# A change to a kernel

A Trainium2 kernel in raw Bass. Each change is traced through the code before it is run; then its result is given, and at the end why.

## The inputs

From the reference program:

~~~python
kernel_name = 'mk_conv_preact_d4_conv_nchw1024_r2_3c9fa2'
~~~

The reference program's inputs, by name, type and shape:

~~~text
x: float32 [8, 512, 32, 32]
L0_conv_conv_w: float32 [512, 537]
L0_conv_conv_b: float32 [512]
L1_conv_in_proj_w: float32 [1536, 512]
L1_conv_in_proj_b: float32 [1536]
L1_conv_dw_w: float32 [512, 1, 3]
L1_conv_dw_b: float32 [512]
L1_conv_dbc_w: float32 [34, 512]
L1_conv_dbc_b: float32 [34]
L1_conv_A_log: float32 [2, 8]
L1_conv_Dparam: float32 [2]
L1_conv_mobius: float32 [2, 4]
L1_conv_out_proj_w: float32 [512, 512]
L1_conv_out_proj_b: float32 [512]
L2_conv_weight: float32 [512, 512]
L2_conv_bias: float32 [512, 1]
L3_conv_weight: float32 [512, 512]
L3_conv_bias: float32 [512, 1]
~~~

## The kernel

This version passes the check below. Parts that the changes do not touch are left out, as marked.

~~~python
from contextlib import ExitStack
import numpy as np
import concourse.bass as bass
from concourse import mybir
F32, F16, I32 = mybir.dt.float32, mybir.dt.float16, mybir.dt.int32
ALU, ACT, AX = mybir.AluOpType, mybir.ActivationFunctionType, mybir.AxisListType
P = 128
B, C, H, W = 8, 512, 32, 32
N = H * W
KC = C // P
HALF = 512
NT = N // P
S, HEADS = 8, 2
# ... lines 14 to 18 left out
TAPS = 25
ROWS_T = P // W
WIN = 2 * P
PITCH = WIN + 4
EPS = 1e-5
REACH = 2 * W + 2
# ... lines 25 to 71 left out
def build(nc, d):
    at, packed = constants()
    with ExitStack() as ctx:
# ... lines 75 to 78 left out
        w_hi = {"L0": sb("w0_hi", [P, KC, C], F16), "in": sb("win_hi", [P, KC, 3 * C], F16),
                "L2": sb("w2_hi", [P, KC, C], F16), "L3": sb("w3_hi", [P, KC, C], F16)}
        w_lo = {"L0": sb("w0_lo", [P, KC, C], F16), "in": sb("win_lo", [P, KC, 3 * C], F16),
                "L2": sb("w2_lo", [P, KC, C], F16), "L3": sb("w3_lo", [P, KC, C], F16)}
# ... lines 83 to 89 left out
        ident, upto, after, same8, after8 = map(const, ("ident", "upto", "after", "same8", "after8"))
        x = sb("x", [P, KC, N])
        x_next = sb("x_next", [P, KC, N])
# ... lines 93 to 117 left out
        norm_row = sb("norm_row", [NT, P])[:, :]
        zero_pad = sb("zero_pad", [2, REACH])[:, :]
        def pair(t):
            v = t[:, 0:KC * N].bitcast(F16).rearrange("p (a k n) -> p a k n", a=2, k=KC)
            return v[:, 0], v[:, 1]
        even_hi, even_lo = pair(even)
        odd_hi, odd_lo = pair(odd)
        conv_in = even[:, 0:KC * (N + 2)].rearrange("p (b n) -> p b n", b=KC)
        conv_out = res[:, 2:4, :]
        yscan = even[:, 0:KC * N].rearrange("p (h c d) -> p h c d", h=HEADS, c=NT)
# ... lines 128 to 130 left out
        gram = rows[:, 0:NT * PITCH].rearrange("p (t w) -> p t w", t=NT)
        near = rows[:, NT * PITCH:NT * (PITCH + 2 * REACH + 1)].rearrange("p (t j) -> p t j", t=NT)
        near_shifts = bass.AP(near.tensor, near.offset, [list(near.ap[0]), [2 * REACH + 1, NT], [W, 5], [1, 5]])
        factors = rows[:, NT * (PITCH + 2 * REACH + 1):NT * (PITCH + 2 * REACH + 1) + 2 * NT * TAPS] \
            .rearrange("p (a t k) -> p a t k", a=2, t=NT)
        corr_tok = work2[:, 3 * HALF:3 * HALF + NT * TAPS].rearrange("p (t k) -> p t k", t=NT)
        corr3 = work[:, N:N + NT * 96].rearrange("p (t a k) -> p t a k", t=NT, a=3)
        xn = x_next[:, :, :].rearrange("p k n -> p (k n)")
        pfac, qfac, pT, qT = (xn[:, a * N:(a + 1) * N] for a in range(4))
        mmat = work[:, 0:N]
        diag = work[:, N:2 * N]
        normed = work[:, :].rearrange("p (b n) -> p b n", b=4)
        tmp = work2[:, 0:3 * HALF].rearrange("p (b n) -> p b n", b=3)
        hst = work2[:, :].rearrange("p (c d) -> p c d", c=7)
        bdbc_sb = sb("bdbc_sb", [P, HEADS * J])
# ... lines 146 to 157 stand in the diff
        d_scan = [nc.dram_tensor(f"d_scan{h}", (N, ROW), F32, kind="Internal").ap() for h in range(HEADS)]
        d_score = nc.dram_tensor("d_score", (P, HEADS * NT), F32, kind="Internal").ap()
        d_y = [nc.dram_tensor(f"d_y{h}", (N, DH), F32, kind="Internal").ap() for h in range(HEADS)]
        B0, BIN, BCONV, BOUT, BL2, BL3, TAP, WMAX, SCL, INV = 0, 4, 16, 20, 24, 28, 32, 44, 48, 52
        WI = {"L0": 0, "in": 1, "L2": 2, "L3": 3}
        names = """w_in_L0 w_in_in w_in_L2 w_in_L3 w_hi_L0 w_hi_in w_hi_L2 w_hi_L3 w_lo_L0 w_lo_in w_lo_rest
# ... lines 164 to 170 stand in the diff
            yt_mm y_gate y_res silu2 half_in""".split()
        s = {n: sem(n) for n in names}
        per = dict(x_in=16 * KC, x_out=16 * KC, gn_raw=36, first_raw=12, first_stat=4, first_sum=1, first_step=4, first_rstd=1, first_bias=1,
# ... lines 174 to 181 stand in the diff
                   fac_8=5 * HEADS, fac_diag=HEADS, fac_tp=4 * HEADS, fac_ptq=4 * HEADS, mm_m=2 * HEADS,
                   m_ev=2 * HEADS, dh_mm=4 * HEADS, h_st=7 * HEADS, y_mm=4 * HEADS, y_ev=4 * HEADS,
                   y_out0=16, y_out1=16, y_in0=16 * NT, y_in1=16 * NT, yt_mm=KC, y_gate=2 * KC, y_res=2 * KC, silu2=8)
        CMP_STEPS = 3 * NT + 2 * NT - 2 + 1
        SCORES = 5 + 2 * 14
        primed = {"x_out": 16}
        def wait(eng, name, i, n):
            if n or name in primed:
# ... lines 190 to 201 stand in the diff
            eng.tensor_tensor(x[:, o, c], src[:, o, c], tmp[:, u % 3, :], ALU.add).then_inc(s[added(u)[0]], 1)
        def split_n(g, n):
            return 8 * g + n + 1
        def in_unit_at(q):
# ... lines 206 to 208 left out
        wsrc = {"L0": (d["w0t"], C), "in": (d["wint"], 3 * C), "L2": (d["w2t"], C), "L3": (d["w3t"], C)}
        flat = lambda t: t[:, :, :].rearrange("p k n -> p (k n)")
        stage = {"L0": flat(x)[:, 0:KC * C], "L2": flat(res)[:, KC * C:2 * KC * C], "L3": odd[:, 0:KC * C]}
        in_stage = [flat(gate)[:, 0:3 * C], flat(gate)[:, 3 * C:6 * C], flat(res)[:, 0:3 * C], flat(x)[:, 5 * C:8 * C]]
        wchunks = {}
        for name in ("L0", "L2", "L3"):
# ... lines 215 to 217 left out
        score_rows = (odd[:, KC * C:KC * C + HEADS * N], xn[:, 0:HEADS * N])
        cmp_room = (rows[:, 0:N + 2 * P], xn[:, HEADS * N:(HEADS + 1) * N + 2 * P])
# ... lines 220 to 225 left out
        def _(eng):
            def weights(name):
                src, n = wsrc[name]
                for k, v in wchunks[name]:
                    eng.dma_start(v, src[k * P:(k + 1) * P, :]).then_inc(s["w_in_" + name], 16)
            weights("L0")
            eng.wait_ge(s["pad_zero"], 1)
            eng.dma_start(bass.AP(d_norm.tensor, d_norm.offset, [[N + REACH, 2], [1, REACH]]), zero_pad).then_inc(s["pad_out"], 16)
            eng.wait_ge(s["pad_out"], 16)
# ... lines 235 to 237 left out
            for k in range(KC):
                eng.dma_start(x_next[:, k, :], d["x"][0, k * P:(k + 1) * P, :]).then_inc(s["x_in"], 16)
            weights("in")
            weights("L2")
            weights("L3")
            eng.dma_start(w_dbc[:, :, :], d["wdbct"].rearrange("(k p) o -> p k o", p=P)).then_inc(s["par_in"], 16)
            eng.dma_start(w_out[:, :, :], d["woutt"].rearrange("(k p) o -> p k o", p=P)).then_inc(s["par_in"], 16)
# ... lines 245 to 265 stand in the diff
                    eng.dma_start(rows4[:, h], d_scan[h].rearrange("(c p) r -> p c r", p=P)).then_inc(s[f"scanrows{h}"], 16)
                for h in range(HEADS):
                    wait(eng, "y_ev", i, 4 * (h + 1))
                    eng.dma_start(d_y[h].rearrange("(c p) r -> p c r", p=P), yscan[:, h]).then_inc(s[f"y_out{h}"], 16)
                if not last:
                    wait(eng, "y_mm", i, 4 * HEADS)
                    for k in range(KC):
                        eng.dma_start(x_next[:, k, :], d["x"][bass.ds(i + 1, 1), k * P:(k + 1) * P, :].rearrange("a p n -> (a p) n")).then_inc(s["x_in"], 16)
                for k in range(KC):
                    wait(eng, added(28 + k)[0], i, added(28 + k)[1])
                    eng.dma_start(d["out"][bass.ds(i, 1), k * P:(k + 1) * P, :].rearrange("a p n -> (a p) n"), x[:, k, :]).then_inc(s["x_out"], 16)
# ... lines 277 to 280 left out
            eng.wait_ge(s["x_out"], B * per["x_out"] + primed["x_out"])
        @block.gpsimd
        def _(eng):
            eng.sem_inc(s["x_out"], primed["x_out"])
            eng.memset(corr_stage, 0.0).then_inc(s["w_corrz"], 1)
            eng.memset(zero_pad, 0.0).then_inc(s["pad_zero"], 1)
# ... lines 287 to 296 left out
            def image(i, last):
                first = isinstance(i, int) and i == 0
                eng.memset(gram[:, :, 0:2], 0.0).then_inc(s["gram_pad"], 1)
                eng.memset(gram[:, :, 2 + WIN:PITCH], 0.0).then_inc(s["gram_pad"], 1)
                eng.memset(gram[:, 0, 2:2 + 64], 0.0).then_inc(s["gram_pad"], 1)
                eng.memset(gram[:, NT - 1, 2 + WIN - 64:2 + WIN], 0.0).then_inc(s["gram_pad"], 1)
                wait(eng, "gn_split", i, 8)
                eng.nop(nofuse=True)
                eng.memset(corr3[:, :, :, TAPS:], 0.0).then_inc(s["gram_pad"], 1)
                wait(eng, "norm_max", i, 1)
                eng.tensor_tensor(square[:, 1, :], square[:, 0, :], minus_half.broadcast_to([P, NT]), ALU.pow).then_inc(s["norm_pow"], 1)
                if first:
# ... lines 309 to 316 stand in the diff
                eng.memset(conv_in[:, :, 0:N + 2:N + 1], 0.0).then_inc(s["conv_pad"], 1)
                wait(eng, "row_ready", i, 1)
                wait(eng, "tok_ev", i, KC)
                eng.nop(nofuse=True)
                for h in range(HEADS):
                    if first:
                        eng.wait_ge(s["p_rank"], h + 1)
                        eng.nop(nofuse=True)
                    for t in range(NT):
                        eng.indirect_dma_start(d_scan[h], bass.IndirectOffsetOnAxis(ap=rank[:, h, t:t + 1], axis=0),
# ... lines 327 to 334 left out
                def gather(h):
# ... lines 336 to 338 left out
                    for t in range(NT):
                        eng.indirect_dma_start(ytok[h][:, t, :], None, d_y[h],
                                               bass.IndirectOffsetOnAxis(ap=rank[:, h, t:t + 1], axis=0)).then_inc(s[f"y_in{h}"], 16)
# ... lines 342 to 345 left out
                for u in range(8, 12):
                    add(eng, i, u, x, 32)
# ... lines 348 to 360 left out
        def _(eng):
# ... lines 362 to 377 left out
            scale = lambda name: par[:, SCL + WI[name]:SCL + WI[name] + 1]
            eng.wait_ge(s["w_scl"], 4)
            for k, v in wchunks["L0"]:
                act(w_hi["L0"][:, k, :], v, ACT.Copy, scale=scale("L0")).then_inc(s["w_hi_L0"], 1)
            for r in range(3):
                act(w_corr[32 * r:32 * r + 32, :], corr_stage[32 * r:32 * r + 32, :], ACT.Copy, scale=par[32 * r:32 * r + 32, SCL:SCL + 1]).then_inc(s["w_hi_L0"], 1)
            eng.wait_ge(s["score_out"], 16)
            eng.dma_start(score_rows[0], d_score.rearrange("p q -> (p q)").unsqueeze(0).broadcast_to([P, HEADS * N])).then_inc(s["score_in"], 16)
# ... lines 386 to 390 left out
            def hi(i, g, n, src):
# ... lines 392 to 401 left out
                if g == 3 and n == 0:
                    wait(eng, "gemm_done", i, 32)
                stat = st if g else st_next
                act(dst[:, k, c], src[:, k, c], ACT.Identity, bias=stat[:, k, 5:6], scale=stat[:, k, 4:5]).then_inc(s["gn_hi"], 1)
            def evac_res(i, u, base, bias, inv, func):
                half, o = divmod(u % 8, KC)
                wait(eng, "gemm_done", i, base + u % 8 + 1)
                if u >= 3:
                    wait(eng, added(u - 3)[0], i, added(u - 3)[1])
                bank = bank_of[base + u % 8]
                act(tmp[:, u % 3, :], ps[bank][:, :], func, bias=par[:, bias + o:bias + o + 1],
                    scale=inv).then_inc(s["gemm_evac"], 1)
            def inv(name):
                return par[:, INV + WI[name]:INV + WI[name] + 1]
            def evac_unit(i, q):
                part, half, o = in_unit_at(q)
                wait(eng, "gemm_done", i, 8 + q + 1)
# ... lines 419 to 424 left out
                act(dst, ps[bank_of[8 + q]][:, :], ACT.Silu, bias=par[:, col:col + 1], scale=inv("in")).then_inc(s["gemm_evac"], 1)
                if part == 1:
                    wait(eng, "gemm_evac", i, 8 + q + 1)
                    act(dst, dst, ACT.Silu).then_inc(s["silu2"], 1)
            for n in range(2 * KC):
                hi(0, 0, n, x_next)
            def late_weights():
                eng.wait_ge(s["w_scl"], 8)
                for n, (k, v) in enumerate(wchunks["in"]):
                    act(v, v, ACT.Copy, scale=scale("in")).then_inc(s["w_sc_in"], 1)
                    eng.wait_ge(s["w_sc_in"], n + 1)
                    act(w_hi["in"][:, k, :], v, ACT.Copy).then_inc(s["w_hi_in"], 1)
# ... lines 437 to 444 stand in the diff
                for n in range(3, 8):
# ... lines 446 to 457 stand in the diff
                    if q >= 5:
                        conv_silu(i, q - 5)
                fill = iter(range(8, 24))
# ... lines 461 to 471 left out
                act(sm[:, 4, :], sm[:, 3, :], ACT.Exp, scale=-1.0).then_inc(s["sp_act"], 1)
# ... lines 473 to 476 left out
                for h in range(HEADS):
                    wait(eng, "fac_mm", i, 2 * h + 2)
                    act(gam[32 * h:32 * h + 8, :], ps[7][32 * h:32 * h + 8, 320:328], ACT.Exp,
                        scale=par[32 * h:32 * h + 8, 60:61]).then_inc(s["fac_gam"], 1)
# ... lines 481 to 484 left out
                    for half in range(2):
                        wait(eng, "fac_tp", i, 4 * h + half + 1)
                        act(pT[:, half * HALF:(half + 1) * HALF], ps[3 + half][:, :], ACT.Copy,
                            scale=const("keep")[:, h:h + 1]).then_inc(s["fac_ptq"], 1)
                    for half in range(2):
                        wait(eng, "fac_tp", i, 4 * h + half + 3)
                        act(qT[:, half * HALF:(half + 1) * HALF], ps[5 + half][:, :], ACT.Copy).then_inc(s["fac_ptq"], 1)
                    filler(1 + h)
                    for j in range(4):
                        wait(eng, "y_mm", i, 4 * h + j + 1)
                        act(yscan[:, h, 2 * j:2 * j + 2, :], ps[3 + j % 2][:, :].rearrange("p (c d) -> p c d", c=2),
                            ACT.Copy).then_inc(s["y_ev"], 1)
                evacs(i, 8, 32, BOUT, 1.0, ACT.Silu)
                evacs(i, 16, 40, BL2, inv("L2"), ACT.Identity)
                for u in range(8):
                    evac_res(i, 24 + u, 48, BL3, inv("L3"), ACT.Identity)
                    if not last and 3 <= u < 7:
                        if u == 3:
                            wait(eng, "gemm_done", i, 48)
# ... lines 504 to 510 stand in the diff
            def tok_evac(i, k):
                wait(eng, "tok_mm", i, k + 1)
                for half in range(2):
                    ins = act(rows4[:, k // 2, 4 * half:4 * half + 4, (k % 2) * P:(k % 2) * P + P],
                              ps[tok_banks[k % 2][half]][:, :].rearrange("p (t c) -> p t c", t=4), ACT.Copy)
# ... lines 516 to 521 left out
        def _(eng):
# ... lines 523 to 570 left out
            def maxima(name, views, col):
                eng.wait_ge(s["w_in_" + name], 16 * len(views) if name != "L0" else 16 * (KC + 3))
# ... lines 573 to 575 left out
            def scales(first, n, rnd):
                eng.wait_ge(s["w_maxt"], rnd + 1)
                eng.tensor_reduce(par[0:n, 62:63], ps[7][0:n, 0:P], AX.X, ALU.max).then_inc(s["w_maxr"], 1)
# ... lines 579 to 583 left out
                eng.tensor_copy(par[:, SCL + first:SCL + first + n], ps[7][:, 0:n]).then_inc(s["w_scl"], 1)
# ... lines 585 to 587 left out
                TS(invs, scl, float(14 << 23), float(-(13 << 23)), ALU.max, ALU.add).then_inc(s["w_scl"], 1)
                eng.wait_ge(s["w_scl"], 4 * rnd + 3)
                TS(scl, invs, -1.0, float(254 << 23), ALU.mult, ALU.add).then_inc(s["w_scl"], 1)
# ... lines 591 to 598 left out
            for n, (k, v) in enumerate(wchunks["L0"]):
                eng.wait_ge(s["w_hi_L0"], n + 1)
                low("L0", k, v).then_inc(s["w_lo_L0"], 1)
# ... lines 602 to 606 left out
            def gn_stats(i, g, k, half, src):
                b, _, raw, _ = stats_of(g)
                if g == 0:
                    eng.wait_ge(s["x_in"], (i + 1) * per["x_in"])
# ... lines 611 to 613 left out
                eng.bn_stats(b[:, k, half, :], src[:, k, half * HALF:(half + 1) * HALF]).then_inc(s[raw], 1)
            def gn_a(i, g, k, src):
# ... lines 616 to 622 left out
                STT(st[:, k, 1:2], st[:, k, 0:1], st[:, k, 0:1], st[:, k, 1:2],
                    ALU.mult, ALU.add).then_inc(s["gn_stat" if g else "first_stat"], 1)
            def gn_b(i, g, k):
                q = 4 * (g - 1) + k
                wait(eng, "gn_sum", i, q + 1)
# ... lines 628 to 632 left out
                TS(st[:, k, 3:4], st[:, k, 2:3], -1.0, EPS, ALU.mult, ALU.add).then_inc(s["gn_var"], 1)
            def gn_c(i, g, n, src):
# ... lines 635 to 643 left out
                if half == 1:
                    wait(eng, "gn_split", i, split_n(g, n - 4))
                TS(normed[:, n % 4, :], src[:, k, half * HALF:(half + 1) * HALF], st[:, k, 4:5], st[:, k, 5:6],
                   ALU.mult, ALU.add).then_inc(s["gn_norm"], 1)
            def gn_d(i, g, n):
# ... lines 649 to 653 left out
                TT(los[:, k, c], normed[:, n % 4, :], his[:, k, c], ALU.subtract).then_inc(s["gn_split"], 1)
            def second_halves(i, g, src):
                gn_c(i, g, 4, src)
                for n in range(5, 8):
# ... lines 658 to 668 stand in the diff
                        gn_b(i, g, k - 1)
                    add(eng, i, 8 * stg + 4 + k, src, base)
                    if k:
                        gn_c(i, g, k - 1, x)
                    gn_a(i, g, k, x)
                    if k:
                        gn_d(i, g, k - 1)
                gn_b(i, g, 3)
                gn_c(i, g, 3, x)
                gn_d(i, g, 3)
                if between:
                    between()
                second_halves(i, g, x)
            def first_stats(i):
                for k in range(KC):
                    gn_stats(i, 0, k, 0, x_next)
            def first_moments(i):
                for k in range(KC):
                    gn_a(i, 0, k, x_next)
            def first_variance(i):
                mean, second, square, var = (st_next[:, :, j] for j in range(4))
                wait(eng, "first_sum", i, 1)
                eng.tensor_copy(st_next[:, :, 0:2], first_ps.rearrange("p (k a) -> p k a", k=KC)).then_inc(s["first_step"], 1)
                wait(eng, "first_step", i, 1)
                TT(square, mean, mean, ALU.mult).then_inc(s["first_step"], 1)
                wait(eng, "first_step", i, 2)
                TT(square, second, square, ALU.subtract).then_inc(s["first_step"], 1)
                wait(eng, "first_step", i, 3)
                TS(var, square, EPS, None, ALU.add).then_inc(s["first_step"], 1)
            def first_norm(i):
                wait(eng, "first_rstd", i, 1)
                STT(st_next[:, :, 5], st_next[:, :, 0], -1.0, st_next[:, :, 4], ALU.mult, ALU.mult).then_inc(s["first_bias"], 1)
                gn_c(i, 0, 0, x_next)
# ... lines 702 to 729 left out
            def count_ranks(h):
# ... lines 731 to 738 left out
                for t in range(NT):
# ... lines 740 to 753 left out
                    STT(cmp_tile[:, 1, :], tile, own, cmp_tile[:, 0, :], ALU.is_lt, ALU.add).then_inc(s["p_count"], 1)
                    c += 1
                    eng.wait_ge(s["p_count"], c)
                    eng.tensor_reduce(counts[:, 2, q:q + 1], cmp_tile[:, 1, :], AX.X, ALU.add).then_inc(s["p_count"], 1)
# ... lines 758 to 760 left out
                eng.tensor_reduce(own, counts[:, :, NT * h:NT * h + NT].rearrange("p a q -> p q a"), AX.X, ALU.add).then_inc(s["p_count"], 1)
# ... lines 762 to 764 left out
            def image(i, last):
                first = isinstance(i, int) and i == 0
                def diagonal_of(t):
                    wait(eng, "gram_ev", i, t + 1)
                    eng.tensor_tensor_reduce(work[:, t * P:(t + 1) * P], gram[:, t, 2 + 64:2 + 64 + P], ident, 1.0, 0.0,
                                             ALU.mult, ALU.add, square[:, 0, t:t + 1]).then_inc(s["gram_d"], 1)
                for t in range(NT):
                    a, z = (64 if t == 0 else 0), (WIN - 64 if t == NT - 1 else WIN)
                    wait(eng, "gram_mm", i, (t | 1) + 1)
                    eng.tensor_copy(gram[:, t, 2 + a:2 + z], gram_ps(t)[:, a:z]).then_inc(s["gram_ev"], 1)
# ... lines 775 to 777 left out
                wait(eng, "gram_d", i, NT)
                TS(square[:, 0, :], square[:, 0, :], 1e-24, None, ALU.max).then_inc(s["norm_max"], 1)
                wait(eng, "norm_t", i, 1)
                eng.tensor_copy(norm_row, ps[7][0:NT, 0:P]).then_inc(s["norm_row"], 1)
                if first:
                    late_scales()
                    late_lows()
                wait(eng, "norm_in", i, 16)
                TT(factors[:, 0].rearrange("p t (r c) -> p t r c", r=5),
                   near_shifts,
                   const("inside").rearrange("p (t r c) -> p t r c", t=NT, r=5), ALU.mult).then_inc(s["norm_m"], 1)
                wait(eng, "norm_m", i, 1)
                TT(factors[:, 1], factors[:, 0], near[:, :, REACH:REACH + 1].broadcast_to([P, NT, TAPS]),
                   ALU.mult).then_inc(s["norm_m"], 1)
                wait(eng, "norm_m", i, 2)
                wait(eng, "gram_in", i, 16 * NT)
                TT(corr3[:, :, :, 0:TAPS], corr_tok.unsqueeze(2).broadcast_to([P, NT, 3, TAPS]),
                   factors[:, 1].unsqueeze(2).broadcast_to([P, NT, 3, TAPS]), ALU.mult).then_inc(s["corr_msk"], 1)
                for half in range(2):
                    wait(eng, "corr_cp", i, half + 1)
                    c = slice(half * HALF, (half + 1) * HALF)
# ... lines 799 to 804 stand in the diff
                    wait(eng, "conv_pad", i, 1)
                    if k >= 2:
                        wait(eng, "tok_mm", i, k - 1)
                    src, dst = conv_in[:, k, :], conv_out[:, k % 2, :]
                    w = [par[:, TAP + 3 * k + j:TAP + 3 * k + j + 1] for j in range(3)]
                    TS(dst, src[:, 1:N + 1], w[1], par[:, BCONV + k:BCONV + k + 1], ALU.mult, ALU.add).then_inc(s["conv_mac"], 1)
                    wait(eng, "conv_mac", i, 3 * k + 1)
                    STT(dst, src[:, 0:N], w[0], dst, ALU.mult, ALU.add).then_inc(s["conv_mac"], 1)
                    wait(eng, "conv_mac", i, 3 * k + 2)
                    STT(dst, src[:, 2:N + 2], w[2], dst, ALU.mult, ALU.add).then_inc(s["conv_mac"], 1)
                wait(eng, "dbc_mm", i, 1)
                dbc = rows4[:, :, :, DH:ROW]
                for h in range(HEADS):
                    ins = TT(rows4[:, h, :, DH:ROW], ps[0][:, 0:NT * HEADS * J].rearrange("p (t h j) -> p h t j", t=NT, h=HEADS)[:, h],
                             bdbc_sb[:, h * J:(h + 1) * J].unsqueeze(1).broadcast_to([P, NT, J]), ALU.add)
# ... lines 820 to 825 left out
                TS(v(5), v(4), 1.0, None, ALU.add).then_inc(s["sp_dve"], 1)
                wait(eng, "sp_dve", i, 2)
                TS(v(7), v(5), -1.0, None, ALU.add).then_inc(s["sp_dve"], 1)
# ... lines 829 to 832 left out
                TT(v(7), v(7), v(3), ALU.add).then_inc(s["sp_dve"], 1)
                TT(v(6), v(6), v(3), ALU.add).then_inc(s["sp_dve"], 1)
# ... lines 835 to 840 left out
                STT(z, z, 0.0, v(6), ALU.max, ALU.add).then_inc(s["sp_dve"], 1)
# ... lines 842 to 845 left out
                ins.then_inc(s["row_ready"], 1)
                if first:
                    count_ranks(1)
# ... lines 849 to 854 stand in the diff
                    for half in range(2):
                        c = slice(half * HALF, (half + 1) * HALF)
                        TT(gate[:, k, c], ps[yt_banks[k][half]][:, :], gate[:, k, c], ALU.mult).then_inc(s["y_gate"], 1)
                        wait(eng, "y_gate", i, 2 * k + half + 1)
                        TT(gate[:, k, c], gate[:, k, c], res[:, k, c], ALU.add).then_inc(s["y_res"], 1)
                if last:
# ... lines 861 to 868 stand in the diff
                dt, wgt, cst_c = r[:, :, DH], r[:, :, DH + 1:DH + 1 + S], r[:, :, DH + 1 + S:ROW]
                wait(eng, f"scanrows{h}", i, 16)
                wait(eng, "fac_mm", i, 2 * h)
# ... lines 872 to 884 left out
                for n, (dst, lo, cols) in enumerate(((pfac, 0, P), (qfac, P, P), (arg8[:, :, :].rearrange("p a s -> p (a s)"), 2 * P, 64))):
                    TT(dst.rearrange("p (c s) -> p c s", s=S), ps[7][:, lo:lo + cols].unsqueeze(2).broadcast_to([P, cols, S]),
# ... lines 887 to 895 left out
                TT(arg8[:, :, :], ps[0][:, :].rearrange("p (a s) -> p a s", s=S), arg8[:, :, :], ALU.mult).then_inc(s["fac_8"], 1)
# ... lines 897 to 900 left out
                eng.tensor_reduce(md8[:, :], arg8[:, :, :], AX.X, ALU.add).then_inc(s["fac_8"], 1)
# ... lines 902 to 905 left out
                TT(m8, m8, deq8[:, h, :].unsqueeze(1).broadcast_to([P, NT, T8]), ALU.add).then_inc(s["fac_8"], 1)
                hp = slice(32 * h, 32 * h + 8)
                for c in range(NT - 1):
# ... lines 909 to 912 left out
                    else:
                        wait(eng, "h_st", i, 7 * h + c)
                        STT(hst[hp, c, :], hst[hp, c - 1, :], gam[hp, c:c + 1], inc, ALU.mult, ALU.add).then_inc(s["h_st"], 1)
                wait(eng, "fac_diag", i, h + 1)
                for half in range(2):
                    wait(eng, "mm_m", i, 2 * h + half + 1)
                    c = slice(half * HALF, (half + 1) * HALF)
                    TT(mmat[:, c], ps[3 + half][:, :], diag[:, c], ALU.add).then_inc(s["m_ev"], 1)
# ... lines 921 to 925 left out
        def _(eng):
# ... lines 927 to 929 left out
            def exchange(rnd, n):
                eng.wait_ge(s["w_maxc"], rnd + 1)
                eng.transpose(ps[7][0:n, 0:P], par[:, WMAX:WMAX + n], ident).then_inc(s["w_maxt"], 1)
                eng.wait_ge(s["w_maxr"], 2 * rnd + 2)
                mm(ps[7][:, 0:n], const("ones")[0:n, :], par[0:n, WMAX:WMAX + n], True, True).then_inc(s["w_maxb"], 1)
            exchange(0, 1)
            eng.wait_ge(s["w_scl"], 1)
            def gn_sum(i, g, k):
                wait(eng, "gn_stat", i, 4 * (g - 1) + k + 1)
                if k:
                    wait(eng, "gn_got", i, 4 * (g - 1) + k)
                if g == 2 and k == 0:
                    wait(eng, "gemm_evac", i, 36)
                mm(gn_ps, const("group_mean"), st[:, k, 0:2], True, True).then_inc(s["gn_sum"], 1)
# ... lines 944 to 946 left out
            def passes(wname, his, los, o, half, k, bank, start, stop):
# ... lines 948 to 950 left out
                for n, (w, v) in enumerate(a):
                    ins = mm(ps[bank][:, :], w[:, k, oc], v[:, k, c], start and n == 0, stop and n == 2)
                return ins
            def behind(i, g, base, ready, part, others=None):
                for k in range(KC):
                    ready(k)
                    for u in range(4):
                        if k == 0:
                            wait(eng, "gemm_evac", i, bank_free[base + u])
# ... lines 960 to 968 stand in the diff
            first_sum(0)
            def image(i, last):
                first = isinstance(i, int) and i == 0
                wait(eng, "gn_split", i, 8)
                for t in range(NT):
                    a, z = (64 if t == 0 else 0), (WIN - 64 if t == NT - 1 else WIN)
                    tok, win = slice(t * P, (t + 1) * P), slice(t * P - 64 + a, t * P - 64 + z)
                    for k in range(KC):
                        for n, (l, r) in enumerate(((even_hi, even_hi), (even_hi, even_lo), (even_lo, even_hi))):
                            ins = mm(gram_ps(t)[:, a:z], l[:, k, tok], r[:, k, win], k == 0 and n == 0, k == KC - 1 and n == 2)
                    ins.then_inc(s["gram_mm"], 1)
                eng.wait_ge(s["w_lo_L0"], KC + 1)
                def main(u, chunks=range(KC)):
                    half, o = divmod(u, KC)
                    for k in chunks:
                        passes("L0", even_hi, even_lo, o, half, k, bank_of[u], k == 0, False)
                def corr_part(u):
                    half, o = divmod(u, KC)
                    mm(ps[bank_of[u]][:, :], w_corr[0:96, o * P:(o + 1) * P], corr[0:96, half * HALF:(half + 1) * HALF],
                       False, True).then_inc(s["gemm_done"], 1)
                def shifts_to_rows(half):
                    for t in range(4):
# ... lines 991 to 996 stand in the diff
                eng.transpose(ps[7][0:NT, 0:P], square[:, 1, :], ident).then_inc(s["norm_t"], 1)
                main(1, (2, 3))
                if first:
                    wait(eng, "norm_row", i, 1)
                    exchange(1, 3)
                main(2)
                wait(eng, "gram_ev", i, NT)
                main(3)
                wait(eng, "norm_row", i, 1)
                wait(eng, "corr_msk", i, 1)
                wait(eng, "gram_pad", i, 5)
# ... lines 1008 to 1043 stand in the diff
                        in_unit(next(fill))
                def tokens(k):
                    wait(eng, "conv_act", i, k + 1)
                    if k == 0:
                        wait(eng, "gemm_evac", i, 16)
                    if k >= 2:
                        wait(eng, "tok_ev", i, k - 1)
                    for t in range(NT):
                        lhsT = conv_out[:, k % 2, t * P:(t + 1) * P]
                        ins = mm(ps[0][:, t * HEADS * J:(t + 1) * HEADS * J], lhsT, w_dbc[:, k, :],
# ... lines 1054 to 1056 left out
                    for t in range(NT):
                        ins = eng.transpose(ps[tok_banks[k % 2][t // 4]][:, (t % 4) * P:(t % 4 + 1) * P],
# ... lines 1059 to 1064 left out
                for h in range(HEADS):
# ... lines 1066 to 1069 left out
                    b7 = ps[7]
# ... lines 1071 to 1096 left out
                    for half in range(2):
                        wait(eng, "fac_ptq", i, 4 * h + (3 if half == 0 else 4))
                        for c in range(4 * half, 4 * half + 4):
                            ins = mm(ps[3 + half][:, (c % 4) * P:(c % 4 + 1) * P], pT[:, c * P:(c + 1) * P],
# ... lines 1101 to 1103 left out
                    for c in range(NT - 1):
                        if c >= 4 and c % 2 == 0:
                            wait(eng, "h_st", i, 7 * h + c - 2)
                        ins = mm(ps[dh_bank(c)][32 * h:32 * h + 8, (c % 2) * DH:(c % 2 + 1) * DH],
# ... lines 1108 to 1111 left out
                    for c in range(NT):
# ... lines 1113 to 1116 left out
                        out = ps[3 + j % 2][:, (c % 2) * DH:(c % 2 + 1) * DH]
# ... lines 1118 to 1123 left out
                def y_chunk(k):
                    if k == 0:
                        wait(eng, "y_ev", i, 4 * HEADS)
                        wait(eng, "h_st", i, 7 * HEADS)
# ... lines 1128 to 1134 stand in the diff
                    ins.then_inc(s["yt_mm"], 1)
                def out_part(u, k):
                    half, o = divmod(u, KC)
                    return mm(ps[bank_of[32 + u]][:, :], w_out[:, k, o * P:(o + 1) * P],
                              gate[:, k, half * HALF:(half + 1) * HALF], k == 0, k == KC - 1)
                def split_part(stg, u, k):
                    half, o = divmod(u, KC)
                    his, los = ((even_hi, even_lo), (odd_hi, odd_lo))[stg % 2]
                    return passes("L%d" % stg, his, los, o, half, k, bank_of[24 + 8 * stg + u], k == 0, k == KC - 1)
                def stage_gemm(stg, base, ready, part):
                    def next_sum():
# ... lines 1146 to 1171 stand in the diff
            image(B - 1, True)
    return nc
def kernel(**inputs):
    import concourse.bacc as bacc
# ... lines 1176 to 1181 left out
    arrays = {
        "x": g["x"].reshape(B, C, N),
# ... lines 1184 to 1203 left out
    d["out"] = nc.dram_tensor("out_x", (B, C, N), F32, kind="ExternalOutput").ap()
# ... lines 1205 to 1207 left out
~~~

## The check

Each version is built for the chip and then run in the instruction-level simulator with its race detector on. The run must end, and the outputs must be finite and agree with the reference within bounds. A version can fail by a data race, a semaphore race, a deadlock, NaN or inf, wrong values, a read of memory that it has not written, or a refusal by the build. The simulator fills memory that was never written with NaN and refuses most reads of bytes that still belong to an earlier tile.

## Change 1, to the kernel above

~~~diff
--- before.py
+++ after.py
@@ -146,12 +146,12 @@
         ps = [ctx.enter_context(nc.psum_tensor(f"bank{i}", [P, HALF], F32)) for i in range(8)]
         gn_ps = ps[7][:, 0:2]
         first_ps = ps[7][:, 0:2 * KC]
-        gram_ps = lambda t: ps[t // 2][:, (t % 2) * WIN:(t % 2 + 1) * WIN]
+        gram_ps = lambda t: ps[2 + t // 2][:, (t % 2) * WIN:(t % 2 + 1) * WIN]
         tok_banks = ((4, 5), (6, 3))
-        yt_banks = ((3, 4), (5, 6), (3, 4), (5, 6))
+        yt_banks = ((3, 4), (5, 6), (3, 4), (3, 4))
         dh_bank = lambda c: 5 + (c // 2) % 2
-        bank_of = ([4, 5, 6, 0, 1, 2, 3, 4] + [0, 1, 2, 3, 5, 6, 4, 0] + [1, 2] * 8
-                   + [0, 1, 2, 7, 3, 4, 5, 6] + [0, 1, 2, 3, 4, 5, 6, 0] + [1, 2, 3, 4, 5, 6, 0, 1])
+        bank_of = ([6, 0, 1, 2, 3, 4, 5, 6] + [0, 1, 2, 3, 4, 5, 6, 0] + [1, 2] * 8
+                   + [0, 1, 2, 7, 5, 6, 3, 4] + [0, 1, 2, 3, 4, 5, 6, 0] + [1, 2, 3, 4, 5, 6, 0, 1])
         bank_free = [max([p + 1 for p in range(n) if bank_of[p] == bank_of[n]], default=0) for n in range(56)]
         d_gram = nc.dram_tensor("d_gram", (NT, P, PITCH), F32, kind="Internal").ap()
         d_norm = nc.dram_tensor("d_norm", (1, N + 2 * REACH), F32, kind="Internal").ap()
@@ -164,7 +164,7 @@
             w_sc_in w_max w_maxc w_maxt w_maxr w_maxb w_scl w_corrz mob_in par_in cst_in score_out score_in
             p_abcd p_sqrt p_count p_zero a_neg p_score p_rank a_in a_exp
             x_in x_out gn_raw first_raw first_stat first_sum first_step first_rstd first_bias gn_stat gn_sum gn_got gn_var gn_neg gn_rstd gn_bias gn_hi gn_norm gn_split
-            pad_zero pad_out gram_mm gram_d norm_t norm_max norm_pow norm_row norm_out norm_in norm_m gram_ev gram_pad gram_out gram_in corr_msk corr_t corr_cp corr_lo
+            pad_zero pad_out gram_mm gram_d norm_t norm_max norm_pow norm_row norm_out norm_in norm_m gram_ev gram_pad gram_out0 gram_out1 gram_out2 gram_out3 gram_in corr_msk corr_t corr_cp corr_lo
             gemm_done gemm_evac res_pool res_dve
             conv_pad conv_mac conv_act tok_mm tok_ev dbc_mm sp_z sp_dve sp_act row_ready scattered0 scattered1 scanrows0 scanrows1
             fac_mv fac_mm fac_arg fac_exp fac_gam fac_pq fac_8 fac_diag fac_tp fac_ptq mm_m m_ev dh_mm h_st y_mm y_ev y_out0 y_out1 y_in0 y_in1
@@ -174,8 +174,8 @@
                    gn_stat=12, gn_sum=12, gn_got=12, gn_var=12, gn_neg=12, gn_rstd=12,
                    gn_bias=12, gn_hi=32, gn_norm=32, gn_split=32,
                    gram_mm=NT, gram_d=NT, norm_t=1, norm_max=1, norm_pow=1, norm_row=1, norm_out=16, norm_in=16, norm_m=2, gram_ev=NT,
-                   gram_pad=5, gram_out=16 * NT // 2, gram_in=16 * NT, corr_msk=1, corr_t=2, corr_cp=2, corr_lo=2,
-                   gemm_done=56, gemm_evac=56, res_pool=20, res_dve=12,
+                   gram_pad=5, gram_out0=16, gram_out1=16, gram_out2=16, gram_out3=16, gram_in=16 * NT, corr_msk=1, corr_t=2, corr_cp=2, corr_lo=2,
+                   gemm_done=56, gemm_evac=56, res_pool=16, res_dve=16,
                    conv_pad=1, conv_mac=3 * KC, conv_act=KC, tok_mm=KC, tok_ev=KC, dbc_mm=1, sp_z=2,
                    sp_dve=10, sp_act=2, row_ready=1, scattered0=16 * NT, scattered1=16 * NT, scanrows0=16, scanrows1=16,
                    fac_mv=8, fac_mm=2 * HEADS, fac_arg=3 * HEADS, fac_exp=3 * HEADS, fac_gam=HEADS, fac_pq=2 * HEADS,
@@ -190,12 +190,14 @@
                 eng.wait_ge(s[name], i * per[name] + n + primed.get(name, 0))
         def added(u):
             stg, v = divmod(u, 8)
+            if stg == 0:
+                return "res_dve", v + 1
             if stg == 3:
-                return "res_pool", 12 + v + 1
-            return ("res_pool", 4 * stg + v + 1) if v < 4 else ("res_dve", 4 * stg + v - 3)
+                return "res_pool", 8 + v + 1
+            return ("res_pool", 4 * (stg - 1) + v + 1) if v < 4 else ("res_dve", 8 + 4 * (stg - 1) + v - 3)
         def add(eng, i, u, src, base):
             half, o = divmod(u % 8, KC)
-            if u in (0, 4):
+            if u == 0:
                 wait(eng, "x_out", i, 0)
             wait(eng, "gemm_evac", i, base + u % 8 + 1)
             c = slice(half * HALF, (half + 1) * HALF)
@@ -245,21 +247,20 @@
             def image(i, last):
                 first = isinstance(i, int) and i == 0
                 wait(eng, "gram_pad", i, 5)
-                for t in range(0, NT, 2):
-                    wait(eng, "gram_ev", i, t + 2)
-                    eng.dma_start(d_gram[t:t + 2].rearrange("t p w -> p t w"), gram[:, t:t + 2, :]).then_inc(s["gram_out"], 16)
-                wait(eng, "norm_row", i, 1)
-                eng.dma_start(d_norm[0, REACH:REACH + N].rearrange("(t p) -> t p", t=NT), norm_row).then_inc(s["norm_out"], 16)
-                wait(eng, "norm_out", i, 16)
-                around = bass.AP(d_norm.tensor, d_norm.offset, [[1, P], [P, NT], [1, 2 * REACH + 1]])
-                eng.dma_start(near, around).then_inc(s["norm_in"], 16)
-                wait(eng, "gram_out", i, 16 * NT // 2)
-                for t in range(NT):
-                    band = bass.AP(d_gram.tensor, d_gram.offset + t * P * PITCH, [[PITCH + 1, P], [W, 5], [1, 5]])
-                    eng.dma_start(corr_tok[:, t, :].rearrange("p (r c) -> p r c", r=5), band).then_inc(s["gram_in"], 16)
+                def band_in(pair):
+                    wait(eng, f"gram_out{pair}", i, 16)
+                    for t in (2 * pair, 2 * pair + 1):
+                        band = bass.AP(d_gram.tensor, d_gram.offset + t * P * PITCH, [[PITCH + 1, P], [W, 5], [1, 5]])
+                        eng.dma_start(corr_tok[:, t, :].rearrange("p (r c) -> p r c", r=5), band).then_inc(s["gram_in"], 16)
+                for pair in range(NT // 2):
+                    wait(eng, "gram_ev", i, 2 * pair + 2)
+                    eng.dma_start(d_gram[2 * pair:2 * pair + 2].rearrange("t p w -> p t w"),
+                                  gram[:, 2 * pair:2 * pair + 2, :]).then_inc(s[f"gram_out{pair}"], 16)
+                    if pair:
+                        band_in(pair - 1)
+                band_in(NT // 2 - 1)
                 if first:
-                    for u in (3, 7):
-                        wait(eng, added(u)[0], i, added(u)[1])
+                    wait(eng, added(7)[0], i, added(7)[1])
                     eng.dma_start(score_rows[1], d_score.rearrange("p q -> (p q)").unsqueeze(0).broadcast_to([P, HEADS * N])).then_inc(s["score_in"], 16)
                 for h in range(HEADS):
                     wait(eng, f"scattered{h}", i, 16 * NT)
@@ -309,8 +310,6 @@
                     for n, (k, v) in enumerate(wchunks["in"]):
                         eng.wait_ge(s["w_hi_in"], n + 1)
                         eng.tensor_tensor(w_lo["in"][:, k, :], v, w_hi["in"][:, k, :], ALU.subtract).then_inc(s["w_lo_in"], 1)
-                for u in range(4):
-                    add(eng, i, u, x_next, 0)
                 rstd(i, 1)
                 wait(eng, "gemm_done", i, 8)
                 eng.nop(nofuse=True)
@@ -437,8 +436,8 @@
                 for name in ("L2", "L3"):
                     for k, v in wchunks[name]:
                         act(w_hi[name][:, k, :], v, ACT.Copy, scale=scale(name)).then_inc(s["w_hi_" + name], 1)
-            def evacs(i, u0, base, bias, scale, func):
-                for u in range(8):
+            def evacs(i, u0, base, bias, scale, func, start=0):
+                for u in range(start, 8):
                     evac_res(i, u0 + u, base, bias, scale, func)
                     if u >= 5:
                         hi(i, u0 // 8 + 1, u - 5, x)
@@ -446,12 +445,20 @@
                     hi(i, u0 // 8 + 1, n, x)
             def image(i, last):
                 first = isinstance(i, int) and i == 0
+                wait(eng, "norm_row", i, 1)
+                eng.dma_start(d_norm[0, REACH:REACH + N].rearrange("(t p) -> t p", t=NT), norm_row).then_inc(s["norm_out"], 16)
+                wait(eng, "norm_out", i, 16)
+                around = bass.AP(d_norm.tensor, d_norm.offset, [[1, P], [P, NT], [1, 2 * REACH + 1]])
+                eng.dma_start(near, around).then_inc(s["norm_in"], 16)
                 if first:
                     late_weights()
-                for half in range(2):
+                def shifts_copy(half):
                     wait(eng, "corr_t", i, half + 1)
                     act(corr[0:96, half * HALF:(half + 1) * HALF], ps[7][0:96, :], ACT.Copy).then_inc(s["corr_cp"], 1)
-                evacs(i, 0, 0, B0, inv("L0"), ACT.Relu)
+                shifts_copy(0)
+                evac_res(i, 0, 0, B0, inv("L0"), ACT.Relu)
+                shifts_copy(1)
+                evacs(i, 0, 0, B0, inv("L0"), ACT.Relu, 1)
                 wait(eng, "conv_pad", i, 1)
                 for q in range(8):
                     evac_unit(i, q)
@@ -504,7 +511,7 @@
                         hi(i + 1, 0, 2 * (u - 3), x_next)
                         hi(i + 1, 0, 2 * (u - 3) + 1, x_next)
                 if not last:
-                    wait(eng, "res_pool", i, 20)
+                    wait(eng, "res_pool", i, 16)
             def conv_silu(i, k):
                 wait(eng, "conv_mac", i, 3 * k + 3)
                 act(conv_out[:, k % 2, :], conv_out[:, k % 2, :], ACT.Silu).then_inc(s["conv_act"], 1)
@@ -658,11 +665,11 @@
                     gn_c(i, g, n, src)
                     gn_d(i, g, n - 1)
                 gn_d(i, g, 7)
-            def adds_norm(i, stg, src, base, before=None, between=None):
+            def adds_norm(i, stg, src, base, between=None):
                 g = stg + 1
-                if before:
-                    before()
                 for k in range(KC):
+                    if stg == 0:
+                        add(eng, i, k, src, base)
                     gn_stats(i, g, k, 0, x)
                 for k in range(KC):
                     if k:
@@ -799,6 +806,7 @@
                     TT(corr[32:64, c], ps[7][32:64, :], corr[32:64, c], ALU.subtract).then_inc(s["corr_lo"], 1)
                 if first:
                     count_ranks(0)
+                    eng.wait_ge(s["w_lo_in"], KC)
                 adds_norm(i, 0, x_next, 0)
                 for k in range(KC):
                     wait(eng, "gemm_evac", i, 8 + 4 + k + 1)
@@ -849,6 +857,9 @@
                 for h in range(HEADS):
                     scan_vec(i, h)
                 for k in range(KC):
+                    if k == 2 and not last:
+                        first_stats(i + 1)
+                        first_moments(i + 1)
                     wait(eng, "yt_mm", i, k + 1)
                     wait(eng, "silu2", i, 8)
                     wait(eng, "gemm_evac", i, 32)
@@ -861,8 +872,8 @@
                     adds_norm(i, 1, x, 32)
                     adds_norm(i, 2, x, 40)
                 else:
-                    adds_norm(i, 1, x, 32, before=lambda: first_stats(i + 1))
-                    adds_norm(i, 2, x, 40, before=lambda: first_moments(i + 1), between=lambda: first_variance(i + 1))
+                    adds_norm(i, 1, x, 32)
+                    adds_norm(i, 2, x, 40, between=lambda: first_variance(i + 1))
                     first_norm(i + 1)
             def scan_vec(i, h):
                 r = rows4[:, h]
@@ -960,9 +971,11 @@
                         ins = part(u, k)
                         if k == KC - 1:
                             ins.then_inc(s["gemm_done"], 1)
-                        if g is not None and (u, k) == (0, 0):
+                        if g == 1 and (u, k) == (0, 0):
+                            gn_sum(i, g, 1)
+                        if g is not None and (u, k) == ((3, 0) if g == 1 else (0, 0)):
                             gn_sum(i, g, 2)
-                        if g is not None and (u, k) == (0, 1):
+                        if g is not None and (u, k) == ((2, 1) if g == 1 else (0, 1)):
                             gn_sum(i, g, 3)
                         if others and (u, k) == (2, 2):
                             others()
@@ -991,6 +1004,8 @@
                         ins = eng.transpose(ps[7][0:96, t * P:(t + 1) * P],
                                             corr3[:, 4 * half + t].rearrange("p a k -> p (a k)"), ident)
                     ins.then_inc(s["corr_t"], 1)
+                if not first:
+                    eng.wait_ge(s["gemm_evac"], i * per["gemm_evac"])
                 main(0)
                 main(1, (0, 1))
                 wait(eng, "norm_pow", i, 1)
@@ -1008,36 +1023,35 @@
                 shifts_to_rows(0)
                 main(4)
                 wait(eng, "corr_lo", i, 1)
-                for u in range(4):
+                corr_part(0)
+                shifts_to_rows(1)
+                for u in (1, 2, 3):
                     corr_part(u)
-                shifts_to_rows(1)
                 main(5)
                 wait(eng, "corr_lo", i, 2)
                 corr_part(4)
                 corr_part(5)
-                main(6, (0,))
-                gn_sum(i, 1, 0)
-                main(6, (1, 2, 3))
+                main(6)
                 corr_part(6)
                 wait(eng, "gemm_evac", i, bank_free[7])
-                main(7, (0,))
-                gn_sum(i, 1, 1)
-                main(7, (1, 2, 3))
+                main(7, (0, 1))
+                gn_sum(i, 1, 0)
+                main(7, (2, 3))
                 corr_part(7)
                 def in_part(q, k):
                     part, half, o = in_unit_at(q)
                     col = (0, 2, 1)[part] * KC + o
                     return passes("in", odd_hi, odd_lo, col, half, k, bank_of[8 + q], k == 0, k == KC - 1)
-                def in_unit(q):
+                def in_unit(q, ready=lambda k: None):
                     wait(eng, "gemm_evac", i, bank_free[8 + q])
                     for k in range(KC):
+                        ready(k)
                         ins = in_part(q, k)
                     ins.then_inc(s["gemm_done"], 1)
                 eng.wait_ge(s["w_lo_in"], KC)
                 behind(i, 1, 8, lambda k: wait(eng, "gn_split", i, split_n(1, k)), in_part)
-                wait(eng, "gn_split", i, split_n(1, 7))
                 for q in range(4, 8):
-                    in_unit(q)
+                    in_unit(q, lambda k: wait(eng, "gn_split", i, split_n(1, 4 + k)) if q == 4 else None)
                 fill = iter(range(8, 24))
                 def filler(n):
                     for _ in range(n):
@@ -1128,7 +1142,7 @@
                     if k % 2 == 0:
                         wait(eng, f"y_in{k // 2}", i, 16 * NT)
                     if k >= 2:
-                        wait(eng, "y_gate", i, 2 * (k - 1))
+                        wait(eng, "y_gate", i, (2, 6)[k - 2])
                     for t in range(NT):
                         ins = eng.transpose(ps[yt_banks[k][t // 4]][:, (t % 4) * P:(t % 4 + 1) * P],
                                             ytok[k // 2][:, t, (k % 2) * P:(k % 2 + 1) * P], ident)
@@ -1146,26 +1160,35 @@
                         wait(eng, "gn_got", i, 12)
                         first_sum(i + 1)
                     behind(i, stg if stg > 1 else None, base, ready, part, next_sum if stg == 3 and not last else None)
-                    ready(7)
                     for u in range(4, 8):
                         wait(eng, "gemm_evac", i, bank_free[base + u])
-                        for k in range(KC):
+                        for k in range(2 if stg == 1 and u < 6 else 0, KC):
+                            if u == 4:
+                                ready(4 + k)
                             ins = part(u, k)
                             if k == 0 and stg < 3 and u >= 6:
                                 gn_sum(i, stg + 1, u - 6)
                         ins.then_inc(s["gemm_done"], 1)
                 def y_ready(n):
-                    if n in (0, 2):
-                        y_chunk(n)
-                        y_chunk(n + 1)
-                    wait(eng, "y_res", i, 2 * n + 1 if n < KC else 2 * KC)
+                    if n == 0:
+                        y_chunk(0)
+                        y_chunk(1)
+                    if n == 2:
+                        wait(eng, "y_res", i, 4)
+                        for u in (4, 5):
+                            out_part(u, 0)
+                            out_part(u, 1)
+                        y_chunk(2)
+                    if n == 3:
+                        y_chunk(3)
+                    wait(eng, "y_res", i, 2 * n + 1 if n < KC else 2 * (n - KC) + 2)
                 eng.wait_ge(s["par_in"], 16 * 10)
                 stage_gemm(1, 32, y_ready, out_part)
                 eng.wait_ge(s["w_lo_rest"], 2 * KC)
                 stage_gemm(2, 40, lambda n: wait(eng, "gn_split", i, split_n(2, n)), lambda u, k: split_part(2, u, k))
                 stage_gemm(3, 48, lambda n: wait(eng, "gn_split", i, split_n(3, n)), lambda u, k: split_part(3, u, k))
                 if not last:
-                    wait(eng, "gemm_evac", i, 56)
+                    wait(eng, "gemm_evac", i, 53)
             image(0, False)
             with eng.Fori(1, B - 1) as i:
                 image(i, False)
~~~

### Trace

1. Hunks in order.
 - Banks: `gram_ps` moves to banks 2-5; `yt_banks` chunk 3 moves to (3,4); `bank_of` entries 0-15 and 36-39 change.
 - Names and `per`: `gram_out` becomes four semaphores; `res_pool` 20 to 16, `res_dve` 12 to 16.
 - `added`/`add`: stage 0 goes to VectorE; the `x_out` wait stays for u=0 only.
 - Sync: gram bands per pair; the norm DMAs leave.
 - Pool: its four stage-0 adds go.
 - ACT: `evacs` gains `start`; the norm DMAs arrive; `evac_res` 0 sits between the two shift copies; end wait 16.
 - VectorE: stage-0 adds in `adds_norm`; a `w_lo_in` wait; first stats and moments move to k==2 of the gate loop.
 - PE: `gn_sum` placement, a `gemm_evac` wait before `main(0)`, `corr_part(0)` before `shifts_to_rows(1)`, readiness per chunk, y chunk order, end wait 53.

2. Gram banks at an image boundary. Units 48..55 use banks 1,2,3,4,5,6,0,1. PE's end wait `gemm_evac` 53 covers units 48..52, so banks 2-5 are evacuated. Units 53, 54, 55 leave banks 6, 0, 1 in use. Does `main(0)` (bank 6) overrun one? `eng.wait_ge(s["gemm_evac"], i * per["gemm_evac"])` sits before it and is the full count. ACT alone evacuates, in order. Closed.

3. Inside stage 0: `main(0)`, `main(1)`, `main(2)` write banks 6, 0, 1 while gram occupies 2-5. `main(3)` is the first on bank 2 and follows `wait(eng, "gram_ev", i, NT)`. Units 4, 5, 6 use 3, 4, 5. Unit 7 reuses bank 6: `bank_free[7]` is 1, met by ACT's `evac_res(i, 0, ...)`. Units 8..15 use 0..6,0 with `bank_free` 2,3,4,5,6,7,8,9. Fill unit 16 (bank 1) needs 10. Tokens on 3-6 and 0 wait `gemm_evac` 16. These agree.

4. Could ACT and PE wait on each other around the shifts? PE: `shifts_to_rows(0)`, `main(4)`, wait `corr_lo` 1, `corr_part(0)`, `shifts_to_rows(1)`. ACT: copy 0, evac 0 (needs `gemm_done` 1), copy 1 (needs `corr_t` 2). VectorE gives `corr_lo` 1 after `corr_cp` 1. Bank 7 is rewritten by `shifts_to_rows(1)` only after `corr_lo` 1, whose producer waited on `corr_cp` 1, so both readers are done. No cycle.

5. Counts of `added`. Stage 0: `res_dve` 1..8. Stage 1: `res_pool` 1..4, `res_dve` 9..12. Stage 2: `res_pool` 5..8, `res_dve` 13..16. Stage 3: `res_pool` 9..16. The totals 16 and 16 match `per`. VectorE issues units 0..3 and then 4..7, so the counts rise in unit order. The hidden lines of `gn_stats` (611-613) are not printed; no verdict can rest on them.

6. `x` as staging in image 0. `in_stage[3]` is flat columns 2560..4095, that is `x[:,2,512:]` and `x[:,3]`. VectorE's add for o=3 would overwrite it while Pool reads `v`. The new `eng.wait_ge(s["w_lo_in"], KC)` precedes `adds_norm`. Does it deadlock? Pool's subtraction needs `w_hi_in`, from ACT `late_weights`, which needs `w_scl` 8 from VectorE `late_scales`, earlier on VectorE. ACT's new wait on `norm_row` is met just before `late_scales`. Closed. For later images the u=0 `x_out` wait covers all four stores of the previous image; Pool's first add needs `gemm_evac` 33, far behind it.

7. `score_rows[1]` overwrites `x_next` rows 0-1. The load now waits only `added(7)`, which is `res_dve` 8; all eight stage-0 readers are VectorE instructions counted by it. Closed.

8. The stage-0 normalisation chain on PE. `gn_sum(i,1,0)` in `main(7)` needs `gn_stat` 1, hence add 4 and `gemm_evac` 5, with `corr_part(4)` already issued. ACT evacuates 5 and then runs `hi` 0. `behind` k=0 waits `gn_split` 9 (`gn_d` 0). After part (0,0) `gn_sum` 1 needs `gn_stat` 2, and `gn_a` 1 precedes `gn_d` 0. It also needs add 5, evacuated before `hi` 0. Part (3,0) then `gn_sum` 2: add 6 needs evac 6, which ACT does after `hi` 0. Part (2,1) waits `gn_split` 10 (`gn_d` 1), then `gn_sum` 3 needs add 7, evacuated after `hi` 1. VectorE reaches each `gn_a(k)` before the `gn_b(k)` that needs the sum. Bank 7 is clear by `corr_lo` 2. The chain runs.

9. Norm DMAs on ACT: `around` reads d_norm's zero margins. ACT never waits `pad_out`. Is that a race? Sync waits `pad_out` 16 before issuing the x loads; VectorE waits `x_in`, and gram, `norm_t` and `norm_row` follow from it, and ACT waits `norm_row`. The margins are ordered transitively. `norm_row` reuse: VectorE waits `norm_in` 16, issued after ACT waited `norm_out`. `near` is last read by VectorE before the next `norm_row`. The Trainium skill's DMA page says the completion semaphore is the ordering between dependent DMAs; `wait(eng, "norm_out", i, 16)` is that wait.

10. Gram bands. The highest index in a band is 127*261 + 4*32 + 4 = 33279, and one t holds 128*260 = 33280 elements, so a band stays inside its own t and `gram_out{pair}` suffices. Each of these semaphores carries one DMA per image. `gram_in` has several in flight, but its only printed wait is for the full 16*NT. `corr_tok` is written after `gram_ev` 4, behind VectorE's earlier reads and PE's reads of `hst`. In image 0 `count_ranks(0)` overwrites `rows`; VectorE has by then waited `gram_in`, which follows every `gram_out`.

11. y chunks. Chunk 0 uses banks 3,4; chunk 1 uses 5,6. `y_ready(2)` waits `y_res` 4, so both halves of chunks 0 and 1 are gated and banks 5,6 read. Then `out_part` units 4,5 (banks 5,6) start with k=0,1. Chunk 2 goes to 3,4 after `y_gate` 2. Chunk 3 goes to 3,4 after `y_gate` 6, which means chunk 2 was read. Do the transposes clear the open sums in 5,6? The PSUM page of the Trainium skill limits the clearing to the bank written, and units 0-3 use 0,1,2,7. Units 4,5 resume at k=2 with start false: ready(6) waits `y_res` 6, ready(7) waits 8. Units 6,7 on 3,4 follow `y_res` 8. No part is done twice or missed.

12. VectorE at k==2 waits for the next image's `x_in`. Sync issues it after `y_ev` and `y_mm` in full, both before `y_chunk(0)`; nothing there needs the later gates. `x_next`'s factor users are finished by `y_mm`. Outside VectorE, `st_next` was last read by ACT's stage-0 `hi`. `first_sum` still runs in `next_sum`. No cycle.

13. Stages 2 and 3: `ready(4 + k)` at u=4 matches half 1, chunk k. The remaining units follow k=3's wait, so all splits are covered. ACT's final `res_pool` 16 frees the `tmp` slots for the next image.

14. Weighing: no fault was found in the printed lines. The riskiest new accesses are PE's early parts into banks 5,6, closed by `wait(eng, "y_res", i, 4)`, and ACT's read of d_norm's margins, closed through `x_in`. What remains is in left-out lines. The forecast is a pass.

Verdict before the run: it passes the check (chance of passing: 85 in 100).

### Result

The version passed the check.

## Why change 1 passed

A near version failed with a data race:

~~~text
RaceCondition: Single-core race (core 0)
WRITE(x) without proper synchronization with prior op READ(x) which is Pool instruction #19, but this WRITE is only synchronized with Pool instructions through #15.
Prior Instruction I-299 :  PL TensorTensor wait:S[w_hi_in]>=4 out=[dt.float16@win_lo_set+4608:[[6144, 128], [1, 1536]]] in=[dt.float32@x_set+2560:[[4096, 128], [1, 1536]], dt.float16@win_hi_set+4608:[[6144, 128], [1, 1536]]] op=AluOpType.subtract  update:S[w_lo_in]++1
[cut]
~~~

From that version to this one:

~~~diff
--- before.py
+++ after.py
@@ -807,4 +807,5 @@
                 if first:
                     count_ranks(0)
+                    eng.wait_ge(s["w_lo_in"], KC)
                 adds_norm(i, 0, x_next, 0)
                 for k in range(KC):
~~~

The easiest break was ownership of `x` in image 0. `in_stage[3]` is `flat(x)[:, 5 * C:8 * C]`, columns 2560 to 4095. Pool reads it in the fourth `w_lo["in"]` subtraction. The change puts all eight stage-0 adds on VectorE. The add of unit 3 writes `x[:, 3, 0:512]`, columns 3072 to 3583; units 6 and 7 write the rest of that range.

Before the change Pool ran units 0 to 3 itself, behind its subtractions in program order, and its add of unit 3 waited for `gemm_evac` 4. That add and VectorE's later adds were covered: ACT's `evac_res` for unit 3 waited for `added(0)`, then a Pool `res_pool` count, and VectorE's first add waits for `gemm_evac` 5. Now `added` gives `res_dve` for stage 0, so that path to Pool is gone.

`eng.wait_ge(s["w_lo_in"], KC)` restores it. The near version differs only by that line. Its message names the read: Pool #19, on `x_set+2560`, waiting `S[w_hi_in]>=4`, while the write is synchronised with Pool only through #15. The writer is not named in what is printed; likely it is the add of unit 3. #15 is likely the `norm_pow` instruction, just before the four subtractions. The deciding rule, that a write must be synchronised with another engine's earlier read, is stated by the message.

On a chip. No chip run of this version is shown, and a pass in the simulator leaves that open.

The trace in hindsight. The forecast was right. Step 6 decided it: it found that VectorE's add for o=3 would overwrite `x` under Pool's read, named the `w_lo_in` wait, and showed that the wait cannot deadlock; the near run confirms that hazard. One detail of step 1 is false: of `bank_of` entries 0-15, entries 8 to 11 and 15 keep their banks, and only 0 to 7 and 12 to 14 change; step 3 works from the new list, so nothing rests on the slip. Step 14 ranked the early parts into banks 5,6 as riskiest, and no failing run bears on them. Step 5 left lines 611 to 613 open, and step 12's claim about `st_next` rests partly on left-out lines; the pass settles both for the simulator only.

To carry over. When adds move from one engine to another and their destination doubles as staging that another instruction reads, list the waits that led back to the reader through the old engine's semaphore, and check that the new engine is still ordered, by its own wait or through other engines' waits, after the last such read.
